# A change to a kernel

A Trainium2 kernel in Tile. Each change is traced through the code before it is run; then its result is given, and at the end why.

## The reference

~~~python
import numpy as np
import jax
import jax.numpy as jnp
def _softmax(x, axis=-1):
    return jax.nn.softmax(x, axis=axis)
def _gelu(x):
    return jax.nn.gelu(x, approximate=True)
def _silu(x):
    return jax.nn.silu(x)
def _sigmoid(x):
    return jax.nn.sigmoid(x)
def _layernorm(x, axis=-1, eps=1e-05):
    m = jnp.mean(x, axis=axis, keepdims=True)
    v = jnp.var(x, axis=axis, keepdims=True)
    return (x - m) / jnp.sqrt(v + eps)
def _scatter_add(tgt, idx, src, axis=0):
    return tgt.at[idx].add(src)
def _segment_sum(src, seg, n):
    return jax.ops.segment_sum(src, seg, n)
kernel_name = 'mk_cond_resid_d1_seqx_r2_4806c4'
def setup_inputs(seed: int=0):
    np.random.seed(seed)
    _w = jnp.asarray
    def _rec_inputs():
        import jax
        import jax.numpy as jnp
        _rk = jax.random.key(seed)
        x = 0.000341 + 1 * jax.random.normal(jax.random.fold_in(_rk, 1), (4, 1024, 512), jnp.float32)
        _lenS = 1024 - jax.random.randint(jax.random.fold_in(_rk, 7), (4,), 0, max(1, 1024 // 4) + 1, jnp.int32)
        _lenS2 = 1024 - jax.random.randint(jax.random.fold_in(_rk, 8), (4,), 0, max(1, 1024 // 4) + 1, jnp.int32)
        cond_512 = -0.003599 + 1.01223 * jax.random.normal(jax.random.fold_in(_rk, 11), (4, 256), jnp.float32)
        return (x, cond_512)
    x, cond_512 = _rec_inputs()
    def _L0_cond_setup():
        import jax, jax.numpy as jnp
        import numpy as np
        B, L, D = (8, 1024, 512)
        key = jax.random.key(seed)
        k0, k1, k2, k3 = jax.random.split(key, 4)
        hidden0 = jax.random.normal(k0, (B, D // 2), dtype=jnp.float32)
        hidden1 = jax.random.normal(k1, (B, D // 2), dtype=jnp.float32)
        x = jax.random.normal(k2, (B, L, D), dtype=jnp.float32)
        W = jax.random.normal(k3, (3 * D, D), dtype=jnp.float32) * (1.0 / np.sqrt(3 * D))
        b = jnp.zeros((D,), dtype=jnp.float32)
        return {'hidden0': hidden0, 'hidden1': hidden1, 'x': x, 'W': W, 'b': b}
    _L0_cond_all = _L0_cond_setup()
    _L0_cond_in = {k: v for k, v in _L0_cond_all.items() if k in ('W', 'b')}
    del _L0_cond_all
    return {'x': x, 'cond_512': cond_512, 'L0_cond_W': _L0_cond_in['W'], 'L0_cond_b': _L0_cond_in['b']}
def reference(x, cond_512, L0_cond_W, L0_cond_b):
    import jax
    import jax.numpy as jnp
    def _L0_cond_ref(hidden0, hidden1, x, W, b):
        import jax, jax.numpy as jnp
        import numpy as np
        B, L, D = (8, 1024, 512)
        hidden = jnp.concatenate([hidden0, hidden1], axis=-1)
        x_mean = jnp.mean(x, axis=1, keepdims=True)
        ones_L = jnp.ones((1, L, 1), dtype=x.dtype)
        fused = jnp.concatenate([x, x_mean * ones_L, hidden[:, None, :] * ones_L], axis=-1)
        relation = jax.nn.relu(jnp.einsum('bld,do->blo', fused, W) + b)
        return relation
    x = x + _L0_cond_ref(cond_512, cond_512, x, L0_cond_W, L0_cond_b)
    return x
_drawn_inputs = setup_inputs
def setup_inputs(seed=0):
    import zlib
    import numpy as np
    out = dict(_drawn_inputs(seed))
    spreads = {'L0_cond_b': (0.0, 0.1)}
    factors = {}
    for name, (base, spread) in spreads.items():
        noise = np.random.default_rng([zlib.crc32(name.encode()), seed]).standard_normal(out[name].shape)
        drawn = base * np.exp(spread * noise) if base else spread * noise
        out[name] = jnp.asarray(drawn.astype(out[name].dtype))
    for name, factor in factors.items():
        out[name] = (out[name] * factor).astype(out[name].dtype)
    return out
~~~

## The kernel

This version passes the check below.

~~~python
from contextlib import ExitStack
import concourse.bass as bass
import concourse.tile as tile
from concourse import mybir
from concourse.masks import make_identity
from concourse._compat import with_exitstack
F32 = mybir.dt.float32
F32R = mybir.dt.float32r
BF16 = mybir.dt.bfloat16
AF = mybir.ActivationFunctionType
ALU = mybir.AluOpType
AX = mybir.AxisListType
PSUM = bass.MemoryType.PSUM
N_WARM = 12
LOG = []
class Plan:
    HANDOVER = 0.15
    def __init__(self, free):
        self.free = dict(free)
        self.todo, self.done = {}, {}
    def at(self, key, time):
        self.done[key] = time
    def add(self, key, costs, deps, urgency, emit):
        self.todo[key] = (costs, list(deps), urgency, emit)
    def wait(self, key, dep):
        self.todo[key][1].append(dep)
    def run(self):
        while self.todo:
            best = None
            for key, (costs, deps, urgency, _) in self.todo.items():
                if not all(d in self.done for d in deps):
                    continue
                ready = max((self.done[d] for d in deps), default=0.0) + self.HANDOVER
                for engine, cost in costs.items():
                    start = max(ready, self.free[engine])
                    if best is None or (start, urgency) < best[:2]:
                        best = (start, urgency, key, engine, cost)
            start, _, key, engine, cost = best
            emit = self.todo.pop(key)[3]
            LOG.append((start, start + cost, engine, key))
            self.free[engine] = start + cost
            self.done[key] = start + cost + (emit(engine) or 0.0)
@with_exitstack
def kernel_body(
    ctx: ExitStack,
    tc: tile.TileContext,
    x: bass.AP,
    cond: bass.AP,
    W: bass.AP,
    b: bass.AP,
    out: bass.AP,
):
    nc = tc.nc
    B, L, D = x.shape
    H = cond.shape[1]
    P = 128
    Q = 32
    NQ = P // Q
    J = D // P
    KH = H // P
    T = 512
    NB = T // Q
    GR = L // T
    NG = B * GR
    HT = T // 2
    HB = NB // 2
    NZ = 6
    LEAD = 11
    const = ctx.enter_context(tc.tile_pool(name="const", bufs=1))
    wpool = ctx.enter_context(tc.tile_pool(name="wpool", bufs=1))
    zpool = ctx.enter_context(tc.tile_pool(name="zpool", bufs=NZ))
    spool = ctx.enter_context(tc.tile_pool(name="spool", bufs=J + LEAD + 2))
    small = ctx.enter_context(tc.tile_pool(name="small", bufs=2))
    rpool = ctx.enter_context(tc.tile_pool(name="rpool", bufs=4))
    opool = ctx.enter_context(tc.tile_pool(name="opool", bufs=3))
    ps_o = ctx.enter_context(tc.tile_pool(name="ps_o", bufs=6, space=PSUM))
    ps_x = ctx.enter_context(tc.tile_pool(name="ps_x", bufs=2, space=PSUM))
    ctx.enter_context(tc.manual_schedule())
    xv = x.rearrange("r (g n t) (i d) -> (r g) i t n d", t=Q, n=NB, i=NQ)
    ov = out.rearrange("r (g n t) (i d) -> (r g) i t n d", t=Q, n=NB, i=NQ)
    Wv = W.rearrange("(s i j a) o -> s i a j o", i=NQ, j=J, a=Q)
    def quarter(i):
        return slice(i * Q, (i + 1) * Q)
    zs = {}
    def load_x(g, n0=0, n1=NB, engines=(nc.sync,) * 4):
        if g not in zs:
            zs[g] = zpool.tile([P, NB, P], F32, tag="z", name=f"z{g}")
        for i in range(NQ):
            engines[i].dma_start(out=zs[g][quarter(i), n0:n1], in_=xv[g, i, :, n0:n1])
    def load_w(w, s, j0=0, j1=J, engines=(nc.sync,) * 4):
        for i in range(NQ):
            engines[i].dma_start(out=w[quarter(i), j0:j1], in_=Wv[s, i, :, j0:j1])
    both = (nc.sync, nc.scalar, nc.sync, nc.gpsimd)
    w_x = wpool.tile([P, J, D], F32, tag="w", name="w_x")
    w_mean = const.tile([P, J, D], F32, name="w_mean")
    load_x(0, 0, HB, both)
    load_w(w_x, 0, 0, J // 2, both)
    load_w(w_x, 0, J // 2, J)
    ident = const.tile([P, P], F32, name="ident")
    make_identity(nc, ident)
    c_sb = const.tile([B, H], F32, name="c_sb")
    nc.gpsimd.dma_start(out=c_sb, in_=cond)
    bT = const.tile([P, J], F32, name="bT")
    for i in range(NQ):
        nc.gpsimd.dma_start(
            out=bT[quarter(i)], in_=b.rearrange("(i j a) -> i a j", i=NQ, j=J)[i]
        )
    load_x(0, HB, NB)
    load_x(1)
    load_w(w_mean, 1)
    warm = const.tile([P, T], BF16, name="warm")
    nc.vector.memset(warm, 0.0)
    ones = const.tile([P, 1], F32, name="ones")
    nc.vector.memset(ones, 1.0)
    table_warm = const.tile([P, 1], F32, name="table_warm")
    nc.scalar.activation(table_warm, ones, AF.Relu)
    pw = ps_x.tile([P, T], F32, tag="aux", name="pw")
    pt = pw[:, : KH * B].rearrange("p (h b) -> p h b", h=KH)
    cT = const.tile([P, KH, B], F32, name="cT")
    for _ in range(N_WARM):
        nc.tensor.matmul(
            pw[:, KH * B :], lhsT=warm[:, :P], rhs=warm[:, KH * B :], start=True, stop=True
        )
    quarters = const.tile([P, NQ, Q], F32, name="quarters")
    w_hi = const.tile([P, J, D], F32R, name="w_hi")
    w_lo = const.tile([P, J, D], F32R, name="w_lo")
    def given(t):
        return t.rearrange("p (i c a) -> p c i a", i=NQ, c=J)
    def reordered(t):
        return t.rearrange("p (c i a) -> p c i a", c=J, i=NQ)
    def split_w_hi(eng, j):
        out_, in_ = reordered(w_hi[:, j, :]), given(w_x[:, j, :])
        if eng is nc.scalar:
            eng.activation(out_, in_, AF.Copy)
        else:
            eng.tensor_copy(out_, in_)
    def split_w_lo(eng, j):
        eng.tensor_tensor(
            reordered(w_lo[:, j, :]),
            given(w_x[:, j, :]),
            reordered(w_hi[:, j, :].bitcast(F32)),
            ALU.subtract,
        )
    xT, hi, lo = {}, {}, {}
    NS = GR + 1
    sums = const.tile([P, B, J, NS], F32, name="sums")
    nc.vector.memset(sums, 0.0)
    def prep_tiles(g):
        hi[g], lo[g] = [], []
    def turn(g, j, t0=0, t1=T):
        if not t0:
            if g > 2:
                xT[g, j] = ps_x.tile([P, T], F32, tag="aux", name=f"xT{g}_{j}")
            elif not j:
                first = opool.tile([P, J, T], F32, tag="o", name=f"xT{g}")
                for k in range(J):
                    xT[g, k] = first[:, k, :]
            hi[g].append(spool.tile([P, T], F32R, tag="hi", name=f"hi{g}_{j}"))
            lo[g].append(spool.tile([P, T], F32R, tag="lo", name=f"lo{g}_{j}"))
        nc.vector.transpose(
            xT[g, j][:, t0:t1].rearrange("p (n t) -> p n t", t=Q),
            zs[g][:, t0 // Q : t1 // Q, j * Q : (j + 1) * Q],
        )
    def split_hi(g, j, t0=0, t1=T):
        r, s = divmod(g, GR)
        if t0:
            s = NS - 1
        nc.scalar.activation(
            hi[g][j][:, t0:t1], xT[g, j][:, t0:t1], AF.Copy,
            accum_out=sums[:, r, j, s : s + 1],
        )
    def split_lo(g, j, t0=0, t1=T):
        nc.vector.tensor_tensor(
            lo[g][j][:, t0:t1], xT[g, j][:, t0:t1], hi[g][j][:, t0:t1].bitcast(F32),
            ALU.subtract,
        )
    wc = const.tile([P, KH * D], F32, name="wc")
    parts, totals = {}, {}
    def cond_weights(eng):
        eng.tensor_tensor(wc, w_cond[:, 0, :], w_cond[:, 1, :], ALU.add)
    def weigh_cond(r):
        for k in range(KH):
            nc.scalar.activation(
                parts[r][:, J + k, :], wc[:, k * D : (k + 1) * D], AF.Copy,
                scale=cT[:, k, r : r + 1],
            )
    def total(r):
        tot = small.tile([P, J], F32, tag="tot", bufs=B, name=f"tot{r}")
        nc.vector.tensor_reduce(tot, sums[:, r], AX.X, ALU.add)
        nc.vector.tensor_scalar(tot, tot, 1.0 / L, None, ALU.mult)
        totals[r] = tot
    def new_terms(r):
        parts[r] = small.tile([P, J + KH, D], F32, tag="terms", bufs=1, name=f"terms{r}")
    def weigh_mean(r, j0=0, j1=J):
        for j in range(j0, j1):
            nc.scalar.activation(
                parts[r][:, j, :], w_mean[:, j, :], AF.Copy, scale=totals[r][:, j : j + 1]
            )
    def add_mean(r, eng):
        t = parts[r]
        eng.tensor_tensor(t[:, 0:2, :], t[:, 0:2, :], t[:, 2:4, :], ALU.add)
        eng.tensor_tensor(t[:, 0, :], t[:, 0, :], t[:, 1, :], ALU.add)
    def add_cond(r, eng):
        t = parts[r]
        for k in range(KH):
            eng.tensor_tensor(t[:, 0, :], t[:, 0, :], t[:, J + k, :], ALU.add)
    def add_partitions(r):
        terms = parts[r]
        turned = terms[:, 1, :]
        nc.vector.transpose(turned, terms[:, 0, :])
        s = small.tile([P, D // Q], F32, tag="s", bufs=B, name=f"s{r}")
        nc.vector.tensor_reduce(s, turned.rearrange("p (k a) -> p k a", a=Q), AX.X, ALU.add)
        parts[r] = s
    biases = {}
    def bias_product(r, po):
        nc.tensor.matmul(
            po[:, : NQ * J], lhsT=quarters.rearrange("p i a -> p (i a)"),
            rhs=parts.pop(r), start=True, stop=True,
        )
    def bias_term(r, po):
        pb = po[:, : NQ * J].rearrange("p (i c) -> p i c", i=NQ)
        t = small.tile([P, J], F32, tag="bias", bufs=B, name=f"bias{r}")
        for i in range(NQ):
            q = quarter(i)
            nc.vector.tensor_tensor(t[q], pb[q, i, :], bT[q], ALU.add)
        biases[r] = t
    def bank(g, c):
        return ps_o.tile([P, T], F32, tag="po", name=f"po{g}_{c}")
    def passes(g):
        return ((w_hi, hi[g]), (w_lo, hi[g]), (w_hi, lo[g]))
    def product(po, g, c, t0=0, t1=T):
        n = 0
        for w, v in passes(g):
            for j in range(J):
                nc.tensor.matmul(
                    po[:, t0:t1], lhsT=w[:, j, c * P : (c + 1) * P], rhs=v[j][:, t0:t1],
                    start=(n == 0), stop=(n == 3 * J - 1),
                )
                n += 1
    def product_in_order(pos, order, t0, t1):
        for n, (w, v, j) in enumerate(order):
            for c in range(J):
                nc.tensor.matmul(
                    pos[c][:, t0:t1], lhsT=w[:, j, c * P : (c + 1) * P], rhs=v[j][:, t0:t1],
                    start=(n == 0), stop=(n == len(order) - 1),
                )
    outs, ys = {}, {}
    def relu(g, c, po, t0=0, t1=T):
        y = rpool.tile([P, T], F32, tag="y", name=f"y{g}_{c}_{t0}")
        nc.scalar.activation(
            y[:, t0:t1], po[:, t0:t1], AF.Relu, bias=biases[g // GR][:, c : c + 1]
        )
        ys[g, c, t0] = y
    def turn_back(g, c, t0=0, t1=T):
        if g not in outs:
            outs[g] = opool.tile([P, NB, P], F32, tag="o", name=f"o{g}")
        nc.vector.transpose(
            outs[g][:, t0 // Q : t1 // Q, c * Q : (c + 1) * Q],
            ys.pop((g, c, t0))[:, t0:t1].rearrange("p (n t) -> p n t", t=Q),
        )
    def add_x(eng, g, n0, n1, c=None):
        d = slice(0, P) if c is None else slice(c * Q, (c + 1) * Q)
        o = outs[g][:, n0:n1, d]
        eng.tensor_tensor(o, o, zs[g][:, n0:n1, d], ALU.add)
    def store(g, n0=0, n1=NB, engines=(nc.sync,) * 4):
        for i in range(NQ):
            engines[i].dma_start(out=ov[g, i, :, n0:n1], in_=outs[g][quarter(i), n0:n1])
    prep_tiles(0)
    prep_tiles(1)
    for j in range(J):
        turn(0, j, 0, HT)
        split_hi(0, j, 0, HT)
    split_w_hi(nc.vector, 0)
    split_w_hi(nc.scalar, 1)
    split_lo(0, 0, 0, HT)
    split_lo(0, 1, 0, HT)
    split_w_hi(nc.vector, 3)
    split_w_hi(nc.scalar, 2)
    split_lo(0, 2, 0, HT)
    split_lo(0, 3, 0, HT)
    for j in range(J):
        split_w_lo(nc.vector if j < J // 2 else nc.gpsimd, j)
    load_x(2)
    w_cond = wpool.tile([P, 2, KH * D], F32, tag="w", name="w_cond")
    nc.sync.dma_start(
        out=w_cond.rearrange("p s (h o) -> p s h o", h=KH),
        in_=W[2 * D : 3 * D].rearrange("(s h p) o -> p s h o", p=P, h=KH),
    )
    for g in range(3, NZ):
        load_x(g)
    for j in range(J):
        turn(0, j, HT, T)
        split_hi(0, j, HT, T)
    for j in range(J):
        split_lo(0, j, HT, T)
    pos = [bank(0, c) for c in range(J)]
    product_in_order(
        pos,
        [(w_hi, hi[0], 0), (w_hi, hi[0], 1), (w_hi, lo[0], 0), (w_hi, lo[0], 1)]
        + [(w_hi, hi[0], 3), (w_hi, hi[0], 2), (w_hi, lo[0], 3), (w_hi, lo[0], 2)]
        + [(w_lo, hi[0], j) for j in range(J)],
        0, HT,
    )
    for h in range(KH):
        nc.tensor.matmul(
            pt[:, h, :], lhsT=c_sb[:, h * P : (h + 1) * P], rhs=ident[:B, :B],
            start=True, stop=True,
        )
    for j in range(J):
        turn(1, j)
        split_hi(1, j)
    split_lo(1, 0)
    total(0)
    for j in range(1, J):
        split_lo(1, j)
    nc.vector.tensor_copy(cT, pt)
    delta = small.tile([P, Q], F32, tag="delta", bufs=1, name="delta")
    nc.vector.tensor_reduce(
        delta, ident.rearrange("p (i a) -> p a i", i=NQ), AX.X, ALU.add
    )
    nc.vector.tensor_copy(quarters, delta.unsqueeze(1).to_broadcast([P, NQ, Q]))
    product_in_order(pos, [(w, v, j) for w, v in passes(0) for j in range(J)], HT, T)
    new_terms(0)
    weigh_mean(0)
    add_mean(0, nc.gpsimd)
    steps = {}
    for g in range(NG):
        for t in (0, HT) if g == NG - 1 else (0,):
            for c in range(J):
                steps[len(steps)] = (g, c, t, t + HT if g == NG - 1 else T)
    LAST = len(steps) - 2 * J
    S_BUFS = J + LEAD + 2
    O_BUFS, Y_BUFS, PO_BUFS = 3, 4, 6
    nc_of = {"pe": nc.tensor, "dve": nc.vector, "act": nc.scalar, "pool": nc.gpsimd}
    banks, state = {}, {"step": J}
    plan = Plan({"pe": 0.0, "dve": 0.3, "act": 0.0, "pool": 2.3, "sp": 0.0})
    plan.at("w_cond", 3.2)
    for g in range(2, NZ):
        plan.at(("load", g), (0.2, 6.1, 9.0, 11.9)[g - 2])
    plan.at(("add_mean", 0), 4.4)
    for n in range(J):
        plan.at(("product", n), 0.0)
    for u in range(2 * J):
        plan.at(("lo", u), 0.0)
    def emit_product(n):
        g, c, t0, t1 = steps[n]
        po = banks.pop(n) if n in banks else bank(g, c)
        banks[n] = po
        product(po, g, c, t0, t1)
        state["step"] = n + 1
    def emit_keep(c):
        if not c:
            state["kept"] = opool.tile([P, J, T], F32, tag="o", name="kept")
        nc.scalar.activation(state["kept"][:, c, :], pos[c], AF.Copy)
    def emit_relu(n):
        g, c, t0, t1 = steps[n]
        if g:
            relu(g, c, banks.pop(n), t0, t1)
        else:
            y = state["kept"][:, c, :]
            nc.scalar.activation(y, y, AF.Relu, bias=biases[0][:, c : c + 1])
            ys[g, c, t0] = y
    def emit_bias_product(r):
        n = state["step"]
        if n + 1 - PO_BUFS < 2 * r * J:
            n += 1
        banks[n] = bank(*steps[n][:2])
        bias_product(r, banks[n])
        plan.wait(("product", n), ("bias", r))
        state["pb", r] = banks[n]
    def emit_store(g):
        store(g)
        if g + NZ < NG:
            load_x(g + NZ)
            plan.at(("load", g + NZ), plan.free["sp"] + 5.0)
        return 4.0
    for n, (g, c, t0, t1) in steps.items():
        r, half = g // GR, t1 - t0 < T
        last = half and n == len(steps) - 1
        if g:
            deps = [("lo", g * J + j) for j in range(J)]
            if n >= PO_BUFS:
                deps.append(("free", n - PO_BUFS))
            if n == (2 * J + 1 if not r else 2 * r * J + PO_BUFS - 1):
                deps.append(("bias_product", r))
            if n > J:
                deps.append(("product", n - 1))
            plan.add(("product", n), {"pe": 1.3 if half else 2.59}, deps, n,
                     lambda e, n=n: emit_product(n))
        else:
            plan.add(("free", n), {"act": 0.48}, [("product", n)], 2 * J - 2,
                     lambda e, c=c: emit_keep(c))
        relu_key = ("free" if g else "relu", n)
        deps = [("product", n), ("bias", r)]
        if g:
            if n >= J + Y_BUFS:
                deps.append(("back", n - Y_BUFS))
        else:
            deps.append(("free", n))
        plan.add(relu_key, {"act": 0.36 if half else 0.57 if g else 0.61}, deps, n + 2,
                 lambda e, n=n: emit_relu(n))
        deps = [relu_key]
        if n > 0:
            deps.append(("back", n - 1))
        if g == 1:
            deps += [("back", j) for j in range(J)]
        elif g >= O_BUFS:
            deps.append(("store", g - O_BUFS))
        plan.add(("back", n), {"dve": 0.335 if half else 0.6}, deps, n + 3,
                 lambda e, a=(g, c, t0, t1): turn_back(*a))
        if not half:
            if c == J - 1:
                for h in range(2):
                    plan.add(("add", g, h), {"dve": 1.14, "pool": 2.3},
                             [("back", n)], n + 8,
                             lambda e, g=g, h=h: add_x(nc_of[e], g, h * HB, (h + 1) * HB))
                plan.add(("store", g), {"sp": 2.0}, [("add", g, h) for h in range(2)], n,
                         lambda e, g=g: emit_store(g))
        else:
            h = t0 // HT
            plan.add(("add", n), {"dve": 0.335, "pool": 0.69}, [("back", n)], n + 4,
                     lambda e, a=(g, h * HB, (h + 1) * HB, c): add_x(nc_of[e], *a))
            if c == J - 1:
                plan.add(("store", g, h), {"sp": 2.0}, [("add", m) for m in range(n - J + 1, n + 1)], n,
                         lambda e, a=(g, h * HB, (h + 1) * HB), h=h: store(
                             *a, (nc.sync, nc.sync, nc.sync, nc.gpsimd) if h else (nc.sync,) * 4))
    def emit_turn(g, j):
        if not j:
            prep_tiles(g)
        turn(g, j)
    for u in range(2 * J, NG * J):
        g, j = divmod(u, J)
        r = g // GR
        urgency = 2 * r * J - 2 + 0.1 * (u % (GR * J))
        deps = [("load", g)]
        if u >= 3 * J + 2:
            deps.append(("lo", u - 2))
        plan.add(("turn", u), {"dve": 0.6}, deps, urgency + 0.05,
                 lambda e, a=(g, j): emit_turn(*a))
        deps = [("turn", u)]
        if u >= S_BUFS:
            g0 = (u - S_BUFS) // J
            deps.append(("product", (g0 + 1) * J - 1))
        plan.add(("hi", u), {"act": 0.61}, deps, urgency, lambda e, a=(g, j): split_hi(*a))
        plan.add(("lo", u), {"dve": 0.6}, [("hi", u)], urgency, lambda e, a=(g, j): split_lo(*a))
    plan.add("wc", {"dve": 1.14}, ["w_cond"], 2 * J - 3, lambda e: cond_weights(nc.vector))
    for r in range(B):
        urgency = 2 * r * J - 1 if r else 2 * J - 3
        if r:
            plan.add(("total", r), {"dve": 0.3},
                     [("lo", u) for u in range(2 * r * J + J, 2 * (r + 1) * J)], urgency,
                     lambda e, r=r: total(r))
            for j in range(J):
                plan.add(("weigh", r, j), {"act": 0.61}, [("total", r), ("add_partitions", r - 1)],
                         urgency, lambda e, r=r, j=j: emit_weigh(r, j))
            plan.add(("add_mean", r), {"pool": 3.6}, [("weigh", r, j) for j in range(J)], urgency,
                     lambda e, r=r: add_mean(r, nc.gpsimd))
        deps = ["wc"] + ([("add_partitions", r - 1)] if r else [])
        plan.add(("weigh_cond", r), {"act": 1.22}, deps, urgency, lambda e, r=r: emit_weigh_cond(r))
        plan.add(("add_cond", r), {"pool": 2.5}, [("weigh_cond", r), ("add_mean", r)], urgency,
                 lambda e, r=r: add_cond(r, nc.gpsimd))
        plan.add(("add_partitions", r), {"dve": 1.33}, [("add_cond", r)], urgency,
                 lambda e, r=r: add_partitions(r))
        deps = [("add_partitions", r), ("free", 2 * r * J - 1 if r else J - 1)]
        plan.add(("bias_product", r), {"pe": 0.22}, deps, -1, lambda e, r=r: emit_bias_product(r))
        plan.add(("bias", r), {"dve": 0.3}, [("bias_product", r)], -1,
                 lambda e, r=r: bias_term(r, state["pb", r]))
    def emit_weigh(r, j):
        if r not in parts:
            new_terms(r)
        weigh_mean(r, j, j + 1)
    def emit_weigh_cond(r):
        if r not in parts:
            new_terms(r)
        weigh_cond(r)
    plan.run()
_INS = ["x", "cond_512", "L0_cond_W", "L0_cond_b"]
_OUTS = [((4, 1024, 512), "float32")]
def kernel(**inputs):
    import numpy as _np
    import concourse.bacc as _bacc
    import concourse.tile as _tile
    from concourse import mybir as _mybir
    from concourse.bass_utils import run_bass_kernel_spmd as _run
    nc = _bacc.Bacc("TRN2", target_bir_lowering=False, num_devices=1)
    arrays, args = {}, []
    for name in _INS:
        a = _np.ascontiguousarray(inputs[name])
        arrays[f"in_{name}_dram"] = a
        args.append(nc.dram_tensor(f"in_{name}_dram", a.shape, _mybir.dt.from_np(a.dtype), kind="ExternalInput").ap())
    for i, (shape, dtype) in enumerate(_OUTS):
        dt = _mybir.dt.from_np(_np.dtype(dtype))
        args.append(nc.dram_tensor(f"out_{i}_dram", shape, dt, kind="ExternalOutput").ap())
    with _tile.TileContext(nc) as tc:
        kernel_body(tc, *args)
    r = _run(nc, [arrays], core_ids=[0])
    return r.results[0]["out_0_dram"]
~~~

## The check

Each version is built for the chip and then run in the instruction-level simulator with its race detector on. The run must end, and the outputs must be finite and agree with the reference within bounds. A version can fail by a data race, a semaphore race, a deadlock, NaN or inf, wrong values, a read of memory that it has not written, or a refusal by the build. The simulator fills memory that was never written with NaN and refuses most reads of bytes that still belong to an earlier tile. Tile gives a tile its slot at its first write; tiles of one tag take their slots in the order in which the code first writes them, while other ready work may be reordered; a deadlock over slots is found when the kernel is built.

## Change 1, to the kernel above

~~~diff
--- before.py
+++ after.py
@@ -12,14 +12,13 @@
 AX = mybir.AxisListType
 PSUM = bass.MemoryType.PSUM
 N_WARM = 12
-LOG = []
 class Plan:
     HANDOVER = 0.15
     def __init__(self, free):
         self.free = dict(free)
         self.todo, self.done = {}, {}
     def at(self, key, time):
-        self.done[key] = time
+        self.done[key] = (time, None)
     def add(self, key, costs, deps, urgency, emit):
         self.todo[key] = (costs, list(deps), urgency, emit)
     def wait(self, key, dep):
@@ -30,16 +29,20 @@
             for key, (costs, deps, urgency, _) in self.todo.items():
                 if not all(d in self.done for d in deps):
                     continue
-                ready = max((self.done[d] for d in deps), default=0.0) + self.HANDOVER
+                options = []
                 for engine, cost in costs.items():
-                    start = max(ready, self.free[engine])
-                    if best is None or (start, urgency) < best[:2]:
-                        best = (start, urgency, key, engine, cost)
+                    start = self.free[engine]
+                    for d in deps:
+                        time, by = self.done[d]
+                        start = max(start, time + (by != "pe" or engine != "pe") * self.HANDOVER)
+                    options.append((start + cost, start, engine, cost))
+                _, start, engine, cost = min(options)
+                if best is None or (start, urgency) < best[:2]:
+                    best = (start, urgency, key, engine, cost)
             start, _, key, engine, cost = best
             emit = self.todo.pop(key)[3]
-            LOG.append((start, start + cost, engine, key))
             self.free[engine] = start + cost
-            self.done[key] = start + cost + (emit(engine) or 0.0)
+            self.done[key] = (start + cost + (emit(engine) or 0.0), engine)
 @with_exitstack
 def kernel_body(
     ctx: ExitStack,
@@ -178,36 +181,33 @@
     parts, totals = {}, {}
     def cond_weights(eng):
         eng.tensor_tensor(wc, w_cond[:, 0, :], w_cond[:, 1, :], ALU.add)
-    def weigh_cond(r):
-        for k in range(KH):
-            nc.scalar.activation(
-                parts[r][:, J + k, :], wc[:, k * D : (k + 1) * D], AF.Copy,
-                scale=cT[:, k, r : r + 1],
-            )
+    terms = {}
+    def weigh_cond(r, k):
+        t = small.tile([P, D], F32, tag=f"cond{k}", bufs=2 - k, name=f"cond{k}_{r}")
+        nc.scalar.activation(
+            t, wc[:, k * D : (k + 1) * D], AF.Copy, scale=cT[:, k, r : r + 1]
+        )
+        terms[r, J + k] = t
     def total(r):
         tot = small.tile([P, J], F32, tag="tot", bufs=B, name=f"tot{r}")
         nc.vector.tensor_reduce(tot, sums[:, r], AX.X, ALU.add)
         nc.vector.tensor_scalar(tot, tot, 1.0 / L, None, ALU.mult)
         totals[r] = tot
-    def new_terms(r):
-        parts[r] = small.tile([P, J + KH, D], F32, tag="terms", bufs=1, name=f"terms{r}")
-    def weigh_mean(r, j0=0, j1=J):
-        for j in range(j0, j1):
-            nc.scalar.activation(
-                parts[r][:, j, :], w_mean[:, j, :], AF.Copy, scale=totals[r][:, j : j + 1]
-            )
-    def add_mean(r, eng):
-        t = parts[r]
-        eng.tensor_tensor(t[:, 0:2, :], t[:, 0:2, :], t[:, 2:4, :], ALU.add)
-        eng.tensor_tensor(t[:, 0, :], t[:, 0, :], t[:, 1, :], ALU.add)
-    def add_cond(r, eng):
-        t = parts[r]
-        for k in range(KH):
-            eng.tensor_tensor(t[:, 0, :], t[:, 0, :], t[:, J + k, :], ALU.add)
+    def weigh_mean(r, j):
+        if not j:
+            parts[r] = small.tile([P, J, D], F32, tag="terms", bufs=1, name=f"terms{r}")
+        t = parts[r][:, j, :]
+        nc.scalar.activation(t, w_mean[:, j, :], AF.Copy, scale=totals[r][:, j : j + 1])
+        terms[r, j] = t
+    def order(r):
+        n = list(range(J + KH))
+        return n[J:] + n[:J] if r else n
+    def add_term(r, n, eng):
+        t = terms[r, order(r)[0]]
+        eng.tensor_tensor(t, t, terms[r, n], ALU.add)
     def add_partitions(r):
-        terms = parts[r]
-        turned = terms[:, 1, :]
-        nc.vector.transpose(turned, terms[:, 0, :])
+        turned = parts[r][:, 1, :]
+        nc.vector.transpose(turned, terms[r, order(r)[0]])
         s = small.tile([P, D // Q], F32, tag="s", bufs=B, name=f"s{r}")
         nc.vector.tensor_reduce(s, turned.rearrange("p (k a) -> p k a", a=Q), AX.X, ALU.add)
         parts[r] = s
@@ -320,9 +320,8 @@
     )
     nc.vector.tensor_copy(quarters, delta.unsqueeze(1).to_broadcast([P, NQ, Q]))
     product_in_order(pos, [(w, v, j) for w, v in passes(0) for j in range(J)], HT, T)
-    new_terms(0)
-    weigh_mean(0)
-    add_mean(0, nc.gpsimd)
+    for j in range(J):
+        weigh_mean(0, j)
     steps = {}
     for g in range(NG):
         for t in (0, HT) if g == NG - 1 else (0,):
@@ -333,15 +332,20 @@
     O_BUFS, Y_BUFS, PO_BUFS = 3, 4, 6
     nc_of = {"pe": nc.tensor, "dve": nc.vector, "act": nc.scalar, "pool": nc.gpsimd}
     banks, state = {}, {"step": J}
-    plan = Plan({"pe": 0.0, "dve": 0.3, "act": 0.0, "pool": 2.3, "sp": 0.0})
+    plan = Plan({"pe": 0.0, "dve": 0.3, "act": 0.0, "pool": 0.0, "sp": 0.0})
     plan.at("w_cond", 3.2)
     for g in range(2, NZ):
         plan.at(("load", g), (0.2, 6.1, 9.0, 11.9)[g - 2])
-    plan.at(("add_mean", 0), 4.4)
+    ADD = {"dve": 0.6, "pool": 1.25}
+    for j in range(J):
+        plan.at(("weigh", 0, j), 0.0)
     for n in range(J):
         plan.at(("product", n), 0.0)
     for u in range(2 * J):
         plan.at(("lo", u), 0.0)
+    held_by = {(2 * r * J or J) + PO_BUFS - 1: r for r in range(B)}
+    RELU, BACK, KEPT, KBACK, CHAIN0, CHAIN, CONDU, ADDU, ROW0, STEPU = 2, 8, 8, 9, 6, 3, 2, 2, 1, 0.1
+    SLACK = 0.5
     def emit_product(n):
         g, c, t0, t1 = steps[n]
         po = banks.pop(n) if n in banks else bank(g, c)
@@ -362,7 +366,7 @@
             ys[g, c, t0] = y
     def emit_bias_product(r):
         n = state["step"]
-        if n + 1 - PO_BUFS < 2 * r * J:
+        if n + 1 - PO_BUFS < (2 * r * J or J):
             n += 1
         banks[n] = bank(*steps[n][:2])
         bias_product(r, banks[n])
@@ -381,8 +385,8 @@
             deps = [("lo", g * J + j) for j in range(J)]
             if n >= PO_BUFS:
                 deps.append(("free", n - PO_BUFS))
-            if n == (2 * J + 1 if not r else 2 * r * J + PO_BUFS - 1):
-                deps.append(("bias_product", r))
+            if n in held_by:
+                deps.append(("bias_product", held_by[n]))
             if n > J:
                 deps.append(("product", n - 1))
             plan.add(("product", n), {"pe": 1.3 if half else 2.59}, deps, n,
@@ -397,7 +401,7 @@
                 deps.append(("back", n - Y_BUFS))
         else:
             deps.append(("free", n))
-        plan.add(relu_key, {"act": 0.36 if half else 0.57 if g else 0.61}, deps, n + 2,
+        plan.add(relu_key, {"act": 0.36 if half else 0.57 if g else 0.61}, deps, n + RELU if g else n + KEPT,
                  lambda e, n=n: emit_relu(n))
         deps = [relu_key]
         if n > 0:
@@ -406,12 +410,12 @@
             deps += [("back", j) for j in range(J)]
         elif g >= O_BUFS:
             deps.append(("store", g - O_BUFS))
-        plan.add(("back", n), {"dve": 0.335 if half else 0.6}, deps, n + 3,
+        plan.add(("back", n), {"dve": 0.335 if half else 0.6}, deps, n + BACK if g else n + KBACK,
                  lambda e, a=(g, c, t0, t1): turn_back(*a))
         if not half:
             if c == J - 1:
                 for h in range(2):
-                    plan.add(("add", g, h), {"dve": 1.14, "pool": 2.3},
+                    plan.add(("add", g, h), {"pool": 2.3},
                              [("back", n)], n + 8,
                              lambda e, g=g, h=h: add_x(nc_of[e], g, h * HB, (h + 1) * HB))
                 plan.add(("store", g), {"sp": 2.0}, [("add", g, h) for h in range(2)], n,
@@ -431,7 +435,7 @@
     for u in range(2 * J, NG * J):
         g, j = divmod(u, J)
         r = g // GR
-        urgency = 2 * r * J - 2 + 0.1 * (u % (GR * J))
+        urgency = 2 * r * J - ROW0 + STEPU * (u % (GR * J))
         deps = [("load", g)]
         if u >= 3 * J + 2:
             deps.append(("lo", u - 2))
@@ -443,36 +447,34 @@
             deps.append(("product", (g0 + 1) * J - 1))
         plan.add(("hi", u), {"act": 0.61}, deps, urgency, lambda e, a=(g, j): split_hi(*a))
         plan.add(("lo", u), {"dve": 0.6}, [("hi", u)], urgency, lambda e, a=(g, j): split_lo(*a))
-    plan.add("wc", {"dve": 1.14}, ["w_cond"], 2 * J - 3, lambda e: cond_weights(nc.vector))
+    plan.add("wc", {"dve": 1.14, "pool": 2.3}, ["w_cond"], CHAIN0, lambda e: cond_weights(nc_of[e]))
     for r in range(B):
-        urgency = 2 * r * J - 1 if r else 2 * J - 3
+        urgency = 2 * r * J - CHAIN if r else CHAIN0
         if r:
             plan.add(("total", r), {"dve": 0.3},
-                     [("lo", u) for u in range(2 * r * J + J, 2 * (r + 1) * J)], urgency,
+                     [("hi", u) for u in range(max(2 * r, 2) * J, 2 * (r + 1) * J)], urgency,
                      lambda e, r=r: total(r))
             for j in range(J):
                 plan.add(("weigh", r, j), {"act": 0.61}, [("total", r), ("add_partitions", r - 1)],
-                         urgency, lambda e, r=r, j=j: emit_weigh(r, j))
-            plan.add(("add_mean", r), {"pool": 3.6}, [("weigh", r, j) for j in range(J)], urgency,
-                     lambda e, r=r: add_mean(r, nc.gpsimd))
-        deps = ["wc"] + ([("add_partitions", r - 1)] if r else [])
-        plan.add(("weigh_cond", r), {"act": 1.22}, deps, urgency, lambda e, r=r: emit_weigh_cond(r))
-        plan.add(("add_cond", r), {"pool": 2.5}, [("weigh_cond", r), ("add_mean", r)], urgency,
-                 lambda e, r=r: add_cond(r, nc.gpsimd))
-        plan.add(("add_partitions", r), {"dve": 1.33}, [("add_cond", r)], urgency,
-                 lambda e, r=r: add_partitions(r))
+                         urgency, lambda e, r=r, j=j: weigh_mean(r, j))
+        for k in range(KH):
+            deps = ["wc"]
+            if r > 1 - k:
+                deps.append(("add_partitions", r - 2 + k))
+            plan.add(("weigh", r, J + k), {"act": 0.61}, deps, urgency + (CONDU if r else 0),
+                     lambda e, r=r, k=k: weigh_cond(r, k))
+        done = ("weigh", r, order(r)[0])
+        for n in order(r)[1:]:
+            plan.add(("add_term", r, n), ADD, [("weigh", r, n), done], urgency + ADDU,
+                     lambda e, r=r, n=n: add_term(r, n, nc_of[e]))
+            done = ("add_term", r, n)
+        deps = [done]
+        plan.add(("add_partitions", r), {"dve": 1.33}, deps, urgency,
+                 lambda e, r=r: add_partitions(r) or SLACK)
         deps = [("add_partitions", r), ("free", 2 * r * J - 1 if r else J - 1)]
         plan.add(("bias_product", r), {"pe": 0.22}, deps, -1, lambda e, r=r: emit_bias_product(r))
         plan.add(("bias", r), {"dve": 0.3}, [("bias_product", r)], -1,
                  lambda e, r=r: bias_term(r, state["pb", r]))
-    def emit_weigh(r, j):
-        if r not in parts:
-            new_terms(r)
-        weigh_mean(r, j, j + 1)
-    def emit_weigh_cond(r):
-        if r not in parts:
-            new_terms(r)
-        weigh_cond(r)
     plan.run()
 _INS = ["x", "cond_512", "L0_cond_W", "L0_cond_b"]
 _OUTS = [((4, 1024, 512), "float32")]
~~~

### Trace

1. The diff, in its order.
 - `Plan`: `LOG` goes, `done` holds `(time, engine)`, and the engine with the earliest end is chosen. PE to PE carries no handover.
 - Mean and cond terms: tag `terms` shrinks from 6 to 4 rows of 512 fp32. New tags are `cond0` (bufs 2) and `cond1` (bufs 1). A dict `terms`, `order`, `add_term` and a new transpose source appear.
 - Upfront: `weigh_mean(0, j)` stays, `add_mean(0)` goes.
 - Planner: initial times, `held_by`, urgencies, the `n + 1 - PO_BUFS < (2 * r * J or J)` test, and `add` of whole groups on Pool only.
 - Row chain: `wc` on DVE or Pool, `total` after `hi`, one key per weigh and per add.

2. Does every reader of `done` cope with tuples? The only readers are `d in self.done` and `time, by = self.done[d]`. The writers are `at`, giving `(time, None)`, and `run`, giving `(…, engine)`. `emit_store` calls `plan.at` too, so it also stores a pair. `add_partitions(r) or SLACK` yields 0.5, and `weigh_cond` and `add_term` yield None, hence 0.0. `min(options)` compares numbers, then strings. The planner's Python holds.

3. Space, since the sum is near the limit. With J=4, KH=2, D=512:
 - `w_mean`, `w_hi`, `w_lo` and tag `w`: 32768.
 - `wc`: 4096.
 - z: 6·8192 = 49152.
 - hi and lo: 2·17·2048 = 69632.
 - y: 8192. o: 24576.
 - ident 512, c_sb 1024, warm 1024, quarters 512, sums 192, bT/cT/ones/table 56: 3320.
 - small: terms 8192, cond0 4096, cond1 2048, delta 128, s 256, tot and bias 128: 14848.

 The total is 206584 bytes. The Trainium skill's SBUF page gives about 208 KiB usable, 212992 bytes. That leaves about 6.2 KiB, and rounding the few small tiles to 32 bytes does not consume it. PSUM stays at 6+2 banks.

4. The body runs under `manual_schedule()`, so the emitted order matters. In straight code like this, a slot cycle needs a new tile's first write emitted no later than the old tile's last access. For `cond0`, row r takes a slot at `("weigh", r, 4)`, which for r>1 waits for `("add_partitions", r - 2)`. With r≥1 `cond0_r` is the accumulator and its last read is the transpose in `add_partitions(r)`. At r=2 the live tiles are cond0_1 and cond0_2, with cond0_0 finished, so two slots suffice. At r=3 the wait is on add_partitions(1), the same pattern.

5. For `cond1`, k=1: `r > 1 - k` is r>0, so the wait is on `("add_partitions", r - 1)`. That follows `add_term(r-1, 5)`, the only reader. One slot suffices.

6. For `terms`, one slot: `weigh_mean(r, 0)` is the allocating call. Could `("weigh", r, 1)` run first, with no `parts[r]`? The four keys share dependencies, engine and urgency, and `(start, urgency) < best[:2]` is strict, so the first inserted wins, j=0. It waits for add_partitions(r-1), whose reduce is the last read of `parts[r-1][:, 1, :]`. Row 0 is written before the plan. Closed.

7. Are sums complete, each term once? Row 0: `order` is 0..5, the accumulator is terms[0,0], and 1,2,3,4,5 are added. Rows 1 to 3: the order is 4,5,0,1,2,3, with accumulator cond0. `done` chains the adds, each after its own weigh. `add_partitions` transposes `terms[r, order(r)[0]]` into row 1 of `parts[r]`, last read by `add_term(r, 1)`, an ancestor in the chain. The semaphores for that overwrite come from tracked accesses. `parts[r] = s` then feeds the PE product as before.

8. Does `total(r)` see all sums after moving from `lo` to `hi`? `range(max(2 * r, 2) * J, 2 * (r + 1) * J)` gives 8..15 for r=1, 16..23 for r=2 and 24..31 for r=3: both groups of the row. The only writers of sums besides the memset are `split_hi` calls. Row 0's total is emitted after groups 0 and 1 have their hi. Complete.

9. Operands: `add_term` and `cond_weights` on Pool touch SBUF only (`small`, `w_cond`, `wc`). The GPSIMD page forbids only PSUM here. `add_x` reads outs and zs, both SBUF. On DVE both inputs start at partition 0. Pool to Pool dependence stays on the same partitions, so each core reads its own 16. The accumulator is read and written in place with equal patterns. A whole tile is passed as operand, as with `tensor_scalar(tot, tot, …)`.

10. PSUM banks, r=0. `held_by` is {9:0, 13:1, 21:2, 29:3}. Until bias 0, relu 4 onward cannot run. Banks 0..3 are freed by `emit_keep`, which bias_product(0) waits for via `("free", 3)`. With state step n≤9, live banks are 4..n-1, at most 5. At n=9, `10-6 < 4` is false, so bank 9 itself is taken, the sixth. At n=8, `3 < 4` holds, so bank 9 is taken first and product 8 takes the remaining one: 4..9, six. At n=4, bank 5 then bank 4 are taken. Fits.

11. r=1: bias_product(1) waits for `("free", 7)`, so steps below 8 are freed and n≥8. Product 13 is held, so live banks are 8..12 at worst and one is free. At n=12, `7 < 8` takes 13, then 12: six. The last row repeats this with 24 and 29, and the steps run to 35, so index n exists. `plan.wait` names product n, not yet emitted. The bias read precedes that product's overwrite.

12. Can the held product starve the chain? bias_product(1) needs hi 8..15, and hi(15) has no product dependence (S_BUFS is 17). For r=2, hi(23) needs product 7, below 21. For r=3, hi(31) needs product 15, below 29, and loads 6 and 7 after stores 0 and 1, which need bias(0). No cycle.

13. The new urgencies delay kept rows: could output slots jam? o1 has `deps += [("back", j) …]`, so kept is dead. Live before it are o0, kept, and xT2 at most. o2 follows product 8, which needs lo 8..11, so xT2 is dead. o3 onward wait for store g-3. y tiles: relu n≥8 waits for back(n-4). hi and lo slots: `("product", (g0 + 1) * J - 1)` is unchanged. xT banks: turn(u) waits for lo(u-2), and pw's last reader is emitted before the plan. All hold whatever the urgencies.

14. Weighing: no fault was met. The riskiest new access is the reuse of `cond0` while an accumulator may be live, closed by the wait on `add_partitions(r - 2)` with two slots. Next is bank supply around `held_by`, closed by `("free", 2 * r * J - 1 if r else J - 1)`. The reordered fp32 adds change only rounding. The version is expected to pass.

Verdict before the run: it passes the check (chance of passing: 90 in 100).

### Result

The version passed the check.

## Why change 1 passed

A near version deadlocked:

~~~text
DeadlockException: Deadlock detected!
Tile po2_2_510 (needed by I-511, InstMatmult from kernel.py::212) is waiting for a slot of tag 'po' of pool 'ps_o' (bufs=6); all of that tag's slots are held by po1_0_348, po1_1_381, po1_2_402, po1_3_429, po2_0_456, po2_1_486.
If the tiles on a line above must be live at the same time, raise bufs= for their tag or give some of them another tag.
  line 493, in kernel: with _tile.TileContext(nc) as tc:
~~~

From that version to this one (the hunks that bear on the fault; 10 others are left out):

~~~diff
--- before.py
+++ after.py
@@ -340,4 +344,7 @@
     for u in range(2 * J):
         plan.at(("lo", u), 0.0)
+    held_by = {(2 * r * J or J) + PO_BUFS - 1: r for r in range(B)}
+    RELU, BACK, KEPT, KBACK, CHAIN0, CHAIN, CONDU, ADDU, ROW0, STEPU = 2, 8, 8, 9, 6, 3, 2, 2, 1, 0.1
+    SLACK = 0.5
     def emit_product(n):
         g, c, t0, t1 = steps[n]
@@ -360,5 +367,5 @@
     def emit_bias_product(r):
         n = state["step"]
-        if n + 1 - PO_BUFS < 2 * r * J:
+        if n + 1 - PO_BUFS < (2 * r * J or J):
             n += 1
         banks[n] = bank(*steps[n][:2])
@@ -379,6 +386,6 @@
             if n >= PO_BUFS:
                 deps.append(("free", n - PO_BUFS))
-            if n == (2 * J + 1 if not r else 2 * r * J + PO_BUFS - 1):
-                deps.append(("bias_product", r))
+            if n in held_by:
+                deps.append(("bias_product", held_by[n]))
             if n > J:
                 deps.append(("product", n - 1))
~~~

The weak place is the supply of six `po` banks before row 0's bias. `relu(4)` frees the first bank of group 1 but needs `("bias", 0)`, whose matmul needs a bank of its own.

The near version held back a product with `n == (2 * J + 1 if not r else ...)`. That asks for step 9 with `r` 0, but step 9 is group 2, so `r = g // GR` is 1. Row 0 covers only steps 0 to 7, so the hold never applied. Products 4 to 9 could take all six banks, which are exactly the message's po1_0 to po2_1. `emit_bias_product(0)` then found `state["step"]` at 10, tested `5 < 0`, and asked for step 10's bank, po2_2. Waiting matmul I-511 is that bias matmul.

Here `held_by` is {9: 0, 13: 1, 21: 2, 29: 3}, looked up by step alone, so product 9 waits for `("bias_product", 0)` under any planned timing. With `(2 * r * J or J)`, a bias at step 8 takes bank 9 and product 8 takes the sixth.

The kernel before the change has the same dead test. Only its planned times, likely with the bias emitted before product 9, protected it. The rule that a tile takes its slot at its first write is stated under "The check"; the six held slots are in the message.

On a chip. No chip run of this version is shown, and a pass in the simulator leaves that open.

The trace in hindsight. The forecast was right. Step 10 decided it: `held_by` holds step 9 for row 0, leaving banks 4 to 8 live when the bias matmul takes its own. Step 14 is false where it says bank supply is "closed by `("free", 2 * r * J - 1 if r else J - 1)`": the near version has that dependency and deadlocks; the line that closes it is `if n in held_by` with entry 9: 0. The trace also never tested the old condition, which no step of row 0 can meet. The other counts recompute: 206584 bytes, last step 35, and products 7 and 15 behind hi 23 and hi 31. The pass settles the slot doubts on `cond0`, `cond1` and `terms`.

To carry over. When a hand-made plan reserves a pool slot by holding back one step, compute the row and group of that step and confirm that the condition can be true there. A dead guard can pass until the planned times change.
